# A change to a kernel

A Trainium2 kernel in raw Bass. Each change is traced through the code before it is run; then its result is given, and at the end why.

## The inputs

The reference program's inputs, by name, type and shape:

~~~text
x: float32 [2, 1024, 256]
ctx_1024: float32 [2, 64, 256]
L0_attn_W_in: float32 [256, 64]
L0_attn_b_in: float32 [64]
L0_attn_W_gate: float32 [256, 256]
L0_attn_b_gate: float32 [256]
L0_attn_W_out: float32 [256, 256]
L0_attn_b_out: float32 [256]
L0_attn_A: float32 [64, 64]
L0_attn_Bm: float32 [64, 64]
L0_attn_C: float32 [256, 64]
L0_attn_D: float32 [256, 64]
L0_xattn_Wq: float32 [256, 256]
L0_xattn_bq: float32 [256]
L0_xattn_Wk: float32 [256, 256]
L0_xattn_bk: float32 [256]
L0_xattn_Wv: float32 [256, 256]
L0_xattn_bv: float32 [256]
L0_xattn_Wo: float32 [256, 256]
L0_xattn_bo: float32 [256]
L0_ffn_Wr: float32 [256, 8]
L0_ffn_br: float32 [8]
L0_ffn_W_up: float32 [4, 256, 682]
L0_ffn_b_up: float32 [4, 682]
L0_ffn_W_down: float32 [8, 682, 256]
L0_ffn_b_down: float32 [8, 256]
~~~

## The kernel

This version passes the check below. Parts that the changes do not touch are left out, as marked.

~~~python
from contextlib import ExitStack
import concourse.bass as bass
from concourse import mybir
def decoder_block(
    nc, x, ctx, w_in, b_in, w_gate, b_gate, w_out, b_out, a_mat, b_mat, c_mat, d_mat,
    wq, bq, wk, bk, wv, bv, wo, bo, wr, br, w_up, b_up, w_down, b_down, out,
):
    F32, F32R, BF16 = mybir.dt.float32, mybir.dt.float32r, mybir.dt.bfloat16
    F16 = mybir.dt.float16
    I32, U32 = mybir.dt.int32, mybir.dt.uint32
    I16 = mybir.dt.int16
    ALU, ACT, AX = mybir.AluOpType, mybir.ActivationFunctionType, mybir.AxisListType
    B, T, D = x.shape
    P = 128
    KC = D // P
    TOK = B * T
    L = 8
    CH = T // L
# ... lines 19 to 21 left out
    TPB = BLK // P
    NS = w_in.shape[1]
# ... lines 24 to 26 left out
    PR = HD // 2
    E = wr.shape[1]
# ... lines 29 to 45 left out
    PAIR = 2
    PAIRS = E // PAIR
    PR_ROWS = 16 * PAIR
# ... lines 49 to 57 left out
    LEVELS = [1 << k for k in range(7)]
    SOFTMAX_AT = (slice(0, NT - TPB), slice(NT - TPB, NT))
    es = ExitStack()
    with es:
# ... lines 62 to 66 left out
        def place(name, shape, dt, at=None):
# ... lines 68 to 80 left out
        ident = place("ident", [P, P], F32)
# ... lines 82 to 144 left out
        HU = place("HU", [P, TOK], F32)
# ... lines 146 to 160 left out
        W1 = place("W1", [P, D], F32)
# ... lines 162 to 167 left out
        PW = place("PW", [NS, L + 1, NS], F32, offset_of["ATT"])
        PB = place("PB", [NS, 6, NS], F32, end_of["PW"])
        TW = place("TW", [NS, 9, NS], F32)
        HS = place("HS", [NS, B, CH + 1], F32)
# ... lines 172 to 182 left out
        def staged(name, shape, dt=F32):
            t = place(name, shape, dt, stage[0])
            stage[0] = end_of[name]
            assert stage[0] <= end_of["PT0"]
            return t
        win_s = staged("win_s", [P, KC, P])
        wg_s = staged("wg_s", [P, KC, D])
# ... lines 190 to 196 stand in the diff
        ctx_s = staged("ctx_s", [P, D])
        ctd_s = staged("ctd_s", [P, KC, B, 2, SE])
        kt_s = staged("kt_s", [P, KC, B * SE])
        kf_s = staged("kf_s", [P, KC, B, 2, SE])
        kh_s = staged("kh_s", [P, KC, B, 2, SE], F32R)
        kl_s = staged("kl_s", [P, KC, B, 2, SE], F32R)
        sel_s = staged("sel_s", [32, PR, 2, SE])
# ... lines 204 to 258 left out
        bank = [es.enter_context(nc.psum_tensor(f"bank{k}", [P, 512], F32)) for k in range(8)]
        step_table = bank[7][:, 256:256 + 8 * ROUNDS].rearrange("p (r j) -> p r j", j=8)
        high_part = bank[7][:, 384:385].bitcast(I32)
        low_bits = bank[7][:, 0:P]
        ident_e = bank[7][:, 392:392 + E]
        def sem(name):
            return es.enter_context(nc.semaphore(name))
        filled = [sem(f"filled{k}") for k in range(8)]
        moved = [sem(f"moved{k}") for k in range(8)]
# ... lines 268 to 272 left out
        def block_of(g, stage):
            t = g - LAG.get(stage, 0)
# ... lines 275 to 283 left out
        def product(name, k):
            turn_of[name] = (k, uses[k])
            uses[k] += 1
        POWERS = [1 << k for k in range(9)]
# ... lines 288 to 292 left out
        for n in range(NB):
            if n + 1 < NB:
                xt_products(n + 1)
            product(("u", n), 2 + n % 2)
            product(("pw", POWERS[n]), 4)
            product(("tw", POWERS[n]), 5)
# ... lines 299 to 325 stand in the diff
            if k in KT_AT:
                product(("kt", KT_AT[k]), KT_AT[k])
            if k in V_AT:
# ... lines 329 to 336 left out
        product(("gate", 3), GATE_BANKS[3])
        y_products(1)
        for g in UNITS:
# ... lines 340 to 350 left out
            for q in GATE_UNITS.get(g, ()):
                product(("gate", q), GATE_BANKS[q])
# ... lines 353 to 398 left out
        for step in expert_steps:
# ... lines 400 to 405 left out
            if step[0] == "dn":
                for h in range(2):
                    product(step + (h,), 3 + h)
        for q in range(NT // 2):
            product(("sum", q), (5, 6, 0, 1, 2, 7)[q % 6])
        def bank_of(name):
            return bank[turn_of[name][0]]
        def wait_filled(eng, name):
            k, u = turn_of[name]
            eng.wait_ge(filled[k], u + 1)
        def wait_moved(eng, name):
            k, u = turn_of[name]
            eng.wait_ge(moved[k], u + 1)
# ... lines 419 to 429 left out
        def sem_filled(name):
            return filled[turn_of[name][0]]
        def sem_moved(name):
            return moved[turn_of[name][0]]
        def added(t):
            q, i = divmod(t, 2)
            return Y[:, t, :] if q < BY_PE else bank_of(("sum", q))[:, i * D:(i + 1) * D]
        x_in = [sem(f"x_in{n}") for n in range(NB)]
        ab_in, cd_in, win_in, wg_in, wout_in, wq_in, wo_in = [
            sem(n) for n in ("ab_in", "cd_in", "win_in", "wg_in", "wout_in", "wq_in", "wo_in")]
        b_in_in = sem("b_in_in")
        kv_in, bias1_in, bias2_in = sem("kv_in"), sem("bias1_in"), sem("bias2_in")
        ident_made, pool_consts = sem("ident_made"), sem("pool_consts")
        ones_made = sem("ones_made")
        head_masks, masks_made = sem("head_masks"), sem("masks_made")
        win_zero, mx_made, starts_zero = sem("win_zero"), sem("mx_made"), sem("starts_zero")
# ... lines 446 to 452 stand in the diff
        KS_IN = 16 * 3 * (PR // KC)
        ln_stats, ln_var, ln_pool, ln_scale = sem("ln_stats"), sem("ln_var"), sem("ln_pool"), sem("ln_scale")
        ln3_shift, ln1_out, ln2_out = sem("ln3_shift"), sem("ln1_out"), sem("ln2_out")
# ... lines 456 to 484 left out
        dve_step, act_step, pool_step = sem("dve_step"), sem("act_step"), sem("pool_step")
        def chain(eng, s):
            count = [0]
            def link(ins):
                count[0] += 1
                ins.then_inc(s, 1)
                eng.wait_ge(s, count[0])
# ... lines 492 to 496 left out
        def _(sp):
# ... lines 498 to 503 left out
            sp.dma_start(cd_s[:, :, 0:NS], c_mat.rearrange("(c p) n -> p c n", p=P)).then_inc(cd_in, 16)
            sp.dma_start(cd_s[:, :, NS:P], d_mat.rearrange("(c p) n -> p c n", p=P)).then_inc(cd_in, 16)
            sp.dma_start(wg_s[:], w_gate.rearrange("(c p) n -> p c n", p=P)).then_inc(wg_in, 16)
            with nc.allow_non_contiguous_dma(reason="short bias columns"):
                sp.dma_start(b_gate_c[:], b_gate.rearrange("(c p) -> p c", p=P)).then_inc(bias1_in, 16)
                sp.dma_start(b_out_all[:], b_out.rearrange("(a n) -> a n", a=1).to_broadcast([P, D]))\
                    .then_inc(bias1_in, 16)
                sp.dma_start(bq_c[:], bq.rearrange("(c p) -> p c", p=P)).then_inc(bias1_in, 16)
# ... lines 512 to 542 left out
            for n in range(NB):
# ... lines 544 to 548 left out
                else:
                    sp.wait_ge(ks_in, KS_IN)
                    sp.wait_ge(km_made, 4)
                    sp.wait_ge(w_lo, 3)
# ... lines 553 to 620 left out
        def _(pool):
            link = chain(pool, pool_step)
            pool.memset(win_s[:, :, 0:NS], 0.0).then_inc(win_zero, 1)
            pool.wait_ge(win_zero, 1)
            pool.memset(ones_b[:], 1.0).then_inc(ones_made, 1)
            link(pool.memset(ident[:], 0.0))
            pool.affine_select(out=ident[:], in_=ident[:], compare_op=ALU.not_equal, fill=1.0,
                               base=0, pattern=[[-1, P]], channel_multiplier=1).then_inc(ident_made, 1)
            pool.wait_ge(ident_made, 1)
            link(pool.memset(mx_s[NS:P, 0:NS], 0.0))
            pool.tensor_copy(mx_s[NS:P, NS:P], ident[NS:P, NS:P]).then_inc(mx_made, 1)
            pool.wait_ge(mx_made, 1)
            link(pool.memset(HU[0:NS, :].rearrange("p (b i c) -> p b i c", b=B, i=L)[:, :, 0, :], 0.0))
            pool.memset(HS[:, :, 0:1], 0.0).then_inc(starts_zero, 1)
# ... lines 635 to 646 left out
            link(pool.memset(reset_g[:, :, 0:1], 0.0))
            link(pool.memset(reset_e[:], 1.0))
            link(pool.memset(reset_e[:, :, 0:1], 0.0))
# ... lines 650 to 655 stand in the diff
            link(pool.memset(VB[0:SE, :, :, 0, DK:DK + 1], 1.0))
            pool.memset(VB[SE:P, :, :, 1, DK:DK + 1], 1.0).then_inc(vb_init, 1)
            pool.wait_ge(vb_init, 2)
            link(pool.memset(sel_s[:], 0.0))
# ... lines 660 to 675 left out
            pool.wait_ge(w_lo, 3)
            pool.wait_ge(bias1_in, 16 * 3)
# ... lines 678 to 694 left out
            def scale(k, width=1, shifted=True):
                at = slice(k, k + width)
                pool.wait_ge(ln_var, k + width)
                link(pool.tensor_scalar(var_eps[:, at].unsqueeze(2), mean_var[:, at, 1:2], EPS, None, ALU.add))
                pool.tensor_tensor(rstd[:, at], var_eps[:, at], neg_half[:, 0:width], ALU.pow).then_inc(ln_pool, 1)
# ... lines 700 to 768 left out
        @block.scalar
        def _(act):
            link = chain(act, act_step)
# ... lines 772 to 779 stand in the diff
                act.wait_ge(arrived, 16)
                act.activation(w[0][:], src[:], ACT.Copy).then_inc(w_hi, 1)
            whole(WIN, win_s, win_in)
            def x_high(n):
                for c in range(KC):
                    wait_filled(act, ("xt", n, c))
                    act.activation(XH[:, n, c], bank_of(("xt", n, c))[:], ACT.Copy).then_inc(xh_made, 1)
            x_high(0)
            for n in range(NB):
# ... lines 789 to 793 left out
                act.activation(HU[NS:P, n * BLK:(n + 1) * BLK], bank_of(("u", n))[NS:P, :], ACT.Identity,
                               bias=b_in_c[NS:P, :]).then_inc(sem_moved(("u", n)), 1)
                m = POWERS[n]
                wait_filled(act, ("tw", m))
                act.activation(TW[:, n + 1, :], bank[5][0:NS, 0:NS], ACT.Copy).then_inc(moved[5], 1)
                if n == 1:
                    whole(WG, wg_s, wg_in)
            whole(WO, wo_s, wo_in)
            def gate_out(g):
                n, c = g // 2, g % 2
# ... lines 804 to 817 stand in the diff
                    for c in range(KC):
# ... lines 819 to 836 stand in the diff
                    act.activation(kt_s[:, c], bank[c][:, 0:B * SE], ACT.Identity, bias=bk_c[:, c:c + 1])\
                        .then_inc(moved[c], 1)
                if k == 2:
                    wait_moved(act, ("kt", 0))
                    wait_moved(act, ("kt", 1))
                    got = kt_s[:].rearrange("p c (b s) -> p c b s", b=B)
                    for h in range(2):
                        act.activation(kf_s[:, :, :, h, :], got, ACT.Copy, scale=half_mask[:, h:h + 1])\
                            .then_inc(kf_made, 1)
                if k == 3:
                    act.wait_ge(kf_made, 2)
                    act.activation(kh_s[:], kf_s[:], ACT.Copy).then_inc(kh_made, 1)
            gate_out(3)
# ... lines 850 to 855 left out
            def exps(m, j):
# ... lines 857 to 865 left out
                act.activation(PT[m % 2][:, j, :], bank_of(("sc", m, j))[:], ACT.Exp, scale=SCALE)\
                    .then_inc(sem_moved(("sc", m, j)), 1)
            def down_high(e, part=None):
# ... lines 869 to 872 left out
                for p, (f, n) in enumerate(((0, 2), (2, 2), (4, 1)) if part is not None else ((0, FC - 1),)):
                    if part in (None, p):
                        act.activation(WDH[:, e % 3, f:f + n], WDR[:, e % 2, f:f + n], ACT.Copy)
# ... lines 876 to 878 left out
            def up_high(g, part=None, half=None):
# ... lines 880 to 885 left out
                if part is None:
                    act.activation(WUH[:, g % 2], WUR[:, g % 2], ACT.Copy).then_inc(wu_hi, 1)
# ... lines 888 to 895 left out
            for g in UNITS:
                n = block_of(g, "x1t")
                if n is not None:
                    for c in range(KC):
                        wait_filled(act, ("x1t", n, c))
                        if n >= 2:
                            wait_filled(act, ("gate", 2 * n))
                            wait_filled(act, ("gate", 2 * n + 1))
                        act.activation(X1[n][:, c], bank[c][:], ACT.Copy).then_inc(moved[c], 1)
# ... lines 905 to 908 left out
                for half in range(2):
# ... lines 910 to 912 left out
                    if half == 0 and block_of(g, "nmt") is not None:
# ... lines 914 to 917 left out
                        if n == 0:
                            act.wait_ge(ks_in, KS_IN)
                            act.wait_ge(km_made, 4)
                            act.wait_ge(w_lo, 3)
                        elif n >= 2:
                            wait_filled(act, ("sc", n - 2, 1))
                        act.activation(QS[KQ:P, n % 2, 0, :], bank[0][0:32, :], ACT.Copy).then_inc(qm_made, 1)
                        act.activation(NMT[0:32, n % 2, :], bank[0][0:32, :], ACT.Copy).then_inc(moved[0], 1)
# ... lines 926 to 937 left out
                if live(g, "att"):
# ... lines 939 to 942 left out
                    act.activation(ATH[:, t % 2], bank_of(("att", t))[:, 0:D], ACT.Copy).then_inc(ath_made, 1)
                n = batch_of(g, 0)
                if n is not None:
# ... lines 946 to 948 left out
                    act.activation(LGT[:], bank_of(("lg", n))[:, 0:P], ACT.Copy).then_inc(sem_moved(("lg", n)), 1)
                if live(g, "x2t"):
# ... lines 951 to 954 left out
                    act.activation(X2T[:, t % TPB, :], bank_of(("x2t", t))[:, 0:D], ACT.Copy)\
                        .then_inc(sem_moved(("x2t", t)), 1)
# ... lines 957 to 965 left out
            act.activation(X[:, :, D:RW], S2[:], ACT.Copy).then_inc(routed_made, 1)
# ... lines 967 to 990 left out
            def middle_high(e, p):
# ... lines 992 to 1003 left out
                if p < FPAIRS - 1:
                    act.activation(MH[:, e % 4, 2 * p:2 * p + 2], mid, ACT.Copy).then_inc(mh_made, 1)
# ... lines 1006 to 1009 left out
            for step in expert_steps:
                e = step[1]
                if step[0] == "gt":
                    if e == 0:
                        wait_filled(act, "first_rows")
                        act.activation(FTH[:, 0, :, 0:P], bank_of("first_rows")[:, 0:TOP].rearrange("p (c n) -> p c n", c=KC),
                                       ACT.Copy).then_inc(fth_made, 1)
                    wait_filled(act, step)
                    if e >= 4:
                        wait_filled(act, ("up", e - 4, FPAIRS - 1))
                    got = bank_of(step)[:, :].rearrange("p (c n) -> p c n", c=KC)
                    at = slice(P if e == 0 else 0, TOP)
                    act.activation(FTH[:, e % 4, :, at], got[:, :, at], ACT.Copy).then_inc(fth_made, 1)
# ... lines 1023 to 1059 left out
        def _(pe):
            order = [0] * 8
            def turn(name):
                k, u = turn_of[name]
                assert order[k] == u, name
                order[k] += 1
                if u:
                    pe.wait_ge(moved[k], u)
                return bank[k]
# ... lines 1069 to 1077 left out
            def keep_busy(b, n):
                for _ in range(n):
                    pe.matmul(bank[b][:, :], ones_b[:], ones_b[:].unsqueeze(1).to_broadcast([P, 4, P]),
                              start=True, stop=True)
            ALLP = slice(None)
            def power(m):
                l = POWERS.index(m)
                o = turn(("pw", m))
                width = m if m <= L // 2 else 1
                pe.wait_ge(tw1_made, 1)
                if m > 1:
                    wait_moved(pe, ("tw", m // 2))
# ... lines 1090 to 1096 stand in the diff
            def x_transposed(n):
                pe.wait_ge(x_in[n], 16)
                for c in range(KC):
                    o = turn(("xt", n, c))
                    for s in range(TPB):
                        last = pe.transpose(o[:, s * P:(s + 1) * P], X[:, TPB * n + s, c * P:(c + 1) * P], ident[:])
                    last.then_inc(sem_filled(("xt", n, c)), 1)
# ... lines 1104 to 1106 left out
            x_transposed(0)
            for n in range(NB):
                if n + 1 < NB:
                    x_transposed(n + 1)
# ... lines 1111 to 1117 stand in the diff
                wait_moved(pe, ("xt", n, 0))
                wait_moved(pe, ("xt", n, 1))
                split_matmuls(o[:, :], [
                    (both(WIN, ALLP, c, ALLP), (XH[:, n, c], XL[:, n, c])) for c in range(KC)
                ]).then_inc(sem_filled(("u", n)), 1)
                power(POWERS[n])
            def scan_constants():
                pe.wait_ge(cd_in, 32)
                o = turn("cd")
                for c in range(KC):
                    last = pe.transpose(o[:, c * P:(c + 1) * P], cd_s[:, c, :], ident[:])
                last.then_inc(filled[0], 1)
                pe.wait_ge(kv_in, 80)
                o = turn("ctx")
                for c in range(KC):
                    last = pe.transpose(o[:, c * P:(c + 1) * P], ctx_s[:, c * P:(c + 1) * P], ident[:])
                last.then_inc(filled[1], 1)
            def output_weight():
                o = turn("w1")
                wait_moved(pe, "cd")
                pe.wait_ge(mx_made, 1)
                pe.matmul(o[:, 0:D], mx_s[:], cdt_s[:], start=True, stop=True).then_inc(filled[3], 1)
            hu4 = HU[:].rearrange("p (b i c) -> p b i c", b=B, i=L)
# ... lines 1141 to 1143 left out
            def gate_half(g, half):
                n, m = g // 2, g % 2
                o = turn(("gate", g)) if half == 0 else bank_of(("gate", g))
                c = half
                for a, b in ((0, 0), (0, 1), (1, 0)):
                    last = pe.matmul(o[:, :], WG[a][:, c, m * P:(m + 1) * P], (XH, XL)[b][:, n, c],
# ... lines 1150 to 1182 stand in the diff
                    m = KT_AT[k]
                    o = turn(("kt", m))
                    wait_moved(pe, "ctx")
# ... lines 1186 to 1188 left out
                    last.then_inc(filled[m], 1)
                if k in V_AT:
# ... lines 1191 to 1195 left out
                    last.then_inc(filled[4 + b], 1)
            wait_moved(pe, ("carry", len(LEVELS) - 1))
            for q in range(4):
                o = turn(("cor", q))
                for i in range(2 * q, 2 * q + 2):
                    if i:
                        last = pe.matmul(o[0:NS, (i % 2) * B * CH:(i % 2 + 1) * B * CH], PW[:, i, :], HS[:, :, 0:CH],
                                         start=True, stop=True)
                last.then_inc(sem_filled(("cor", q)), 1)
            wait_moved(pe, "w1")
            pe.wait_ge(w_lo, 3)
            pe.wait_ge(wout_in, 16)
            pe.wait_ge(wq_in, 16)
            def state_output(n):
                pe.wait_ge(h_start, 1)
                wait_moved(pe, ("cor", 2 * (n % 2)))
                wait_moved(pe, ("cor", 2 * (n % 2) + 1))
                for c in range(KC):
                    o = turn(("y", n, c))
                    pe.matmul(o[:, :], W1[:, c * P:(c + 1) * P], HU[:, n * BLK:(n + 1) * BLK], start=True, stop=True)\
                        .then_inc(sem_filled(("y", n, c)), 1)
            state_output(0)
            gate_half(3, 0)
            gate_half(3, 1)
            state_output(1)
            def mixer_out(t):
# ... lines 1222 to 1228 left out
                last.then_inc(sem_filled(("z1", t)), 1)
            def transposed(n):
                pe.wait_ge(ln1_out, TPB * (n + 1))
                for c in range(KC):
# ... lines 1233 to 1235 left out
                    last.then_inc(filled[c], 1)
            def queries(n, c):
# ... lines 1238 to 1242 left out
                last.then_inc(sem_filled(("q", n, c)), 1)
            def high_scores(t, c):
# ... lines 1245 to 1250 left out
                pe.matmul(o[:, :], QH[:, n % 2, c, s * P:(s + 1) * P],
                          KM[:, n // 2, c].rearrange("p h k -> p (h k)"), start=True, stop=True)\
                    .then_inc(sem_filled(("mx", t, c)), 1)
            def maxima_transposed(n):
# ... lines 1255 to 1259 left out
                last.then_inc(filled[0], 1)
            def scores(m, j):
# ... lines 1262 to 1271 left out
                pe.matmul(o[:, :], KS[:, j, m // 2, :], QS[:, r, j, :], start=True, stop=True)\
                    .then_inc(sem_filled(("sc", m, j)), 1)
            def weighted(t, half):
# ... lines 1275 to 1284 left out
                if half == 1:
                    last.then_inc(sem_filled(("pv", t)), 1)
            def attention_transposed(t):
# ... lines 1288 to 1291 left out
                last.then_inc(sem_filled(("att", t)), 1)
            def attention_out(t):
# ... lines 1294 to 1297 left out
                ]).then_inc(sem_filled(("z2", t)), 1)
            def x2_transposed(t):
# ... lines 1300 to 1303 left out
                last.then_inc(sem_filled(("x2t", t)), 1)
            def router_sums():
                pe.wait_ge(bias2_in, 16 * (6 + NG))
                pe.wait_ge(pool_consts, 1)
# ... lines 1308 to 1310 left out
                last.then_inc(sem_filled("wrm"), 1)
            def logits(n, parts):
# ... lines 1313 to 1320 left out
                if TPB - 1 in parts:
                    last.then_inc(sem_filled(("lg", n)), 1)
            def logits_transposed(n):
                o = turn(("lgt", n))
                wait_moved(pe, ("lg", n))
                pe.transpose(o[:, 0:P], LGT[:], ident[:]).then_inc(sem_filled(("lgt", n)), 1)
# ... lines 1327 to 1371 left out
            pe.transpose(o[:, 0:P], S2[:].rearrange("p t e -> p (t e)"), ident[:]).then_inc(filled[0], 1)
            pe.wait_ge(masks_made, 1)
            for r in range(ROUNDS):
# ... lines 1375 to 1378 left out
                pe.matmul(o[:, 0:3], same_expert[:], cnt[:, r, :], start=False, stop=True)\
                    .then_inc(sem_filled(("tot", r)), 1)
            pe.wait_ge(rt_made, 1)
            o = turn("thr")
            pe.matmul(o[:, 0:E], ones_f[:], rt[:], start=True, stop=True).then_inc(filled[3], 1)
# ... lines 1384 to 1390 left out
            pe.matmul(o[:, 0:P], ident_b[:], flat(cig), start=False, stop=True).then_inc(filled[4], 1)
# ... lines 1392 to 1400 left out
            pe.matmul(o[:, 0:P], ident_b[:], flat(cie), start=False, stop=True).then_inc(filled[5], 1)
            def slot_numbers(k):
# ... lines 1403 to 1407 left out
                last.then_inc(sem_filled(("ids", k)), 1)
            def row_numbers(k):
# ... lines 1410 to 1414 left out
                last.then_inc(sem_filled(("idx", k)), 1)
# ... lines 1416 to 1425 left out
            def tokens(e):
                if e == 0:
# ... lines 1428 to 1431 left out
                    last.then_inc(sem_filled("first_rows"), 1)
# ... lines 1433 to 1438 left out
                last.then_inc(sem_filled(("gt", e)), 1)
            def up(e, p):
# ... lines 1441 to 1465 left out
                last.then_inc(sem_filled(("up", e, p)), 1)
            def down(e):
                pe.wait_ge(wd_hi, e + 1)
                wait_down_low(pe, e)
                for h, p in ((0, 0), (1, 0), (0, 1), (0, 2), (1, 1), (1, 2)):
# ... lines 1471 to 1474 left out
                    for f in range(2 * p, 2 * p + 2):
# ... lines 1476 to 1479 left out
                        else:
                            pe.matmul(o[:, 0:D], ML[:, e % 4, f, cols], WDL[:, e % 3, f], start=False, stop=True)\
                                .then_inc(filled[3 + h], 1)
# ... lines 1483 to 1488 left out
            def row_products(q, h):
# ... lines 1490 to 1495 left out
                if h == 1 and q < BY_PE:
                    last.then_inc(sem_filled(("sum", q)), 1)
            def loaded_sum(q):
# ... lines 1499 to 1502 left out
                last.then_inc(sem_filled(("sum", q)), 1)
# ... lines 1504 to 1516 left out
        def _(dve):
            link = chain(dve, dve_step)
            def low(w, src, n):
                dve.wait_ge(w_hi, n)
                dve.tensor_tensor(w[1][:], src[:], w[0][:].bitcast(F32), ALU.subtract).then_inc(w_lo, 1)
            low(WIN, win_s, 1)
            def x_low(n):
                for c in range(KC):
                    dve.wait_ge(xh_made, KC * n + c + 1)
                    dve.tensor_tensor(XL[:, n, c], bank_of(("xt", n, c))[:], XH[:, n, c].bitcast(F32), ALU.subtract)\
                        .then_inc(sem_moved(("xt", n, c)), 1)
            def head_rows():
                dve.wait_ge(pool_consts, 1)
# ... lines 1530 to 1539 left out
            dve.tensor_copy(mx_s[0:NS, :], bank[3][0:NS, 0:P]).then_inc(moved[3], 1)
            wait_moved(dve, "ab")
            dve.tensor_copy(TW[:, 0, :], mx_s[0:NS, 0:NS]).then_inc(tw1_made, 1)
            for n in range(NB):
                if n + 1 < NB:
                    x_low(n + 1)
                if n == 1:
                    head_rows()
                m = POWERS[n]
# ... lines 1549 to 1554 stand in the diff
            def masks(part):
                if part == 0:
                    for k, (sh, m) in ((2, (0, 7)), (3, (0, 1)), (4, (1, 7)), (5, (4, 1))):
                        dve.tensor_scalar(pbits[:, k:k + 1], pidx[:], sh, m, ALU.logical_shift_right,
# ... lines 1559 to 1562 left out
                if part == 1:
                    dve.tensor_copy(pf[:, 2:6], pbits[:, 2:6])
                    link(dve.tensor_copy(ident_b[:], ident[:]))
                    dve.tensor_scalar(taken_b[:], ident[:], -float(FAR), None, ALU.mult)
                if part == 3:
                    for b in range(B):
                        dve.tensor_scalar(chunk_start[:, b:b + 1], pf[:, 6:7], float(L), float(b * T), ALU.mult,
# ... lines 1570 to 1589 left out
                    a, b, sh = ((1, 2, 2), (2, 4, 4), (4, 8, 8), (8, ROUNDS, 16))[part - 6]
                    link(dve.tensor_scalar(steps[:, a:b, :], steps[:, 0:b - a, :], 2.0 ** -sh, None, ALU.mult))
                if part == 9:
                    for a, b in ((0, HIGH_ROUNDS), (HIGH_ROUNDS, ROUNDS)):
# ... lines 1594 to 1623 stand in the diff
                    dve.wait_ge(vb_init, 2)
                    dve.wait_ge(kv_in, 80)
                    got, bias = [w.rearrange("p (j h d) -> p j h d", j=PR, h=2) for w in (bank[4 + b][:, 0:D], bv_all[:])]
                    dve.tensor_tensor(VB[0:SE, b, :, 0, 0:DK], got[0:SE, :, 0, :], bias[0:SE, :, 0, :], ALU.add)\
                        .then_inc(vb_made, 1)
                    dve.tensor_tensor(VB[SE:P, b, :, 1, 0:DK], got[SE:P, :, 1, :], bias[SE:P, :, 1, :], ALU.add)\
# ... lines 1630 to 1635 stand in the diff
                i0 = 1 if q == 0 else 0
                to = hu4[:, :, 2 * q + i0:2 * q + 2, :]
                got = bank_of(name)[0:NS, :].rearrange("p (i b c) -> p b i c", i=2, b=B)[:, :, i0:, :]
                dve.tensor_tensor(to, to, got, ALU.add).then_inc(sem_moved(name), 1)
            def gated(n):
                for c in range(KC):
                    wait_filled(dve, ("y", n, c))
                    wait_moved(dve, ("gate", 2 * n + c))
                    dve.tensor_tensor(G[:, n, c], bank_of(("y", n, c))[:], G[:, n, c], ALU.mult)\
                        .then_inc(sem_moved(("y", n, c)), 1)
            gated(0)
            gated(1)
            def add(which, t, name):
# ... lines 1649 to 1652 left out
                dve.tensor_tensor(r, bank_of(name)[:, 0:D], r, ALU.add).then_inc(sem_moved(name), 1)
# ... lines 1654 to 1661 left out
            def maxima(t, c):
# ... lines 1663 to 1665 left out
                dve.tensor_reduce(NMF[:, t % 2, c * half:(c + 1) * half],
                                  bank_of(name)[:].rearrange("p (h k) -> p h k", k=SE), AX.X, ALU.max,
                                  negate=True).then_inc(sem_moved(name), 1)
# ... lines 1669 to 1682 left out
            def biased(n):
# ... lines 1684 to 1686 left out
                got = bank_of(("lgt", n))[:, 0:P].rearrange("p (s e) -> p s e", s=TPB)[:, :, 0:E]
# ... lines 1688 to 1692 left out
                dve.tensor_tensor(to, to, br_all[:].unsqueeze(1).to_broadcast([P, TPB, E]), ALU.add)\
                    .then_inc(sem_moved(("lgt", n)), 1)
            def centred():
                wait_filled(dve, "wrm")
                dve.scalar_tensor_tensor(wr_s[:], bank_of("wrm")[:, 0:32].unsqueeze(1).to_broadcast([P, KC, 32]), -1.0 / D,
                                         wr_s[:], ALU.mult, ALU.add).then_inc(sem_moved("wrm"), 1)
# ... lines 1699 to 1717 left out
            def attended(t):
# ... lines 1719 to 1721 left out
                dve.tensor_tensor(ATT[:, t % TPB, :].rearrange("p (h d) -> p h d", d=DK), weighted_sums(t)[:, :, 0:DK],
                                  REC[:, t % 2, :].unsqueeze(2).to_broadcast([P, HD, DK]), ALU.mult)\
                    .then_inc(sem_moved(("pv", t)), 1)
            for g in UNITS:
# ... lines 1726 to 1754 left out
                for c in range(KC):
                    n = block_of(g - c, "q")
                    if n is not None:
                        dve.wait_ge(q_hi, KC * n + c + 1)
                        dve.scalar_tensor_tensor(QL[:, n % 2, c], bank_of(("q", n, c))[:], bq_c[:, c:c + 1],
                                                 QH[:, n % 2, c].bitcast(F32), ALU.add, ALU.subtract)\
                            .then_inc(sem_moved(("q", n, c)), 1)
                if live(g, "att"):
                    t = g - LAG["att"]
                    dve.wait_ge(ath_made, t + 1)
                    dve.tensor_tensor(ATL[:, t % 2].rearrange("p c k -> p (c k)"), bank_of(("att", t))[:, 0:D],
                                      ATH[:, t % 2].rearrange("p c k -> p (c k)").bitcast(F32), ALU.subtract)\
                        .then_inc(sem_moved(("att", t)), 1)
# ... lines 1768 to 1807 left out
            for r in range(ROUNDS):
# ... lines 1809 to 1815 left out
                if r == 0:
                    dve.tensor_scalar(bits[:, 1], found, 0xFFFF, None, ALU.bitwise_and).then_inc(moved[0], 1)
# ... lines 1818 to 1830 left out
                dve.scalar_tensor_tensor(junk_n[:], bank_of(name)[:, 0:3], TOP - 0.5, steps[:, r, 0:3], ALU.is_ge,
                                         ALU.mult, accum_out=back[:, r:r + 1]).then_inc(sem_moved(name), 1)
# ... lines 1833 to 1842 left out
            dve.tensor_tensor(ge[:], probs, limit, ALU.is_ge).then_inc(moved[3], 1)
# ... lines 1844 to 1849 left out
            dve.tensor_scalar(flat(slot_g), bank[4][:, 0:P], FAR - 1.0, None, ALU.add).then_inc(moved[4], 1)
# ... lines 1851 to 1874 left out
            def by_slot(k):
                rows = slice(0, PR_ROWS)
                wait_filled(dve, ("ids", k))
                got = bank_of(("ids", k))[rows, 0:PR_ROWS].rearrange("p (l e) -> p e l", e=PAIR)
# ... lines 1879 to 1926 left out
            for step in expert_steps:
                e = step[1]
                if step[0] == "gt":
                    got = bank_of(step)[:, :].rearrange("p (c n) -> p c n", c=KC)
# ... lines 1931 to 2029 left out
~~~

## The check

Each version is built for the chip and then run in the instruction-level simulator with its race detector on. The run must end, and the outputs must be finite and agree with the reference within bounds. A version can fail by a data race, a semaphore race, a deadlock, NaN or inf, wrong values, a read of memory that it has not written, or a refusal by the build. The simulator fills memory that was never written with NaN and refuses most reads of bytes that still belong to an earlier tile.

## Change 1, to the kernel above

~~~diff
--- before.py
+++ after.py
@@ -190,7 +190,9 @@
         wo_s = staged("wo_s", [P, KC, D])
         wk_s = staged("wk_s", [P, KC, D])
         wv_s = staged("wv_s", [P, KC, D])
-        ab_s = staged("ab_s", [P, NS])
+        ab2_s = staged("ab2_s", [P, P])
+        ab_s = ab2_s[:, 0:NS]
+        zb_s = staged("zb_s", [P, P])
         mx_s = staged("mx_s", [P, P])
         cd_s = staged("cd_s", [P, KC, P])
         cdt_s = staged("cdt_s", [P, D])
@@ -299,27 +301,24 @@
         product("cd", 0)
         product("ctx", 1)
         product("w1", 3)
-        STEP_GATES = {0: [(0, 0)], 6: [(0, 1)], 7: [(1, 0)]}
-        CARRY_GATES = {4: [(1, 1)], 5: [(2, 0)], 6: [(2, 1)]}
+        CARRY_GATES = {0: [(0, 0)], 1: [(0, 1)], 4: [(1, 0)], 5: [(1, 1)], 6: [(2, 0), (2, 1)]}
         TABLES_AT = {19: (0, 1), 20: (3, 2), 21: (4,), 22: (5, 6), 23: (7, 8), 24: (9,)}
         GATE_UNITS = {-1: (4, 5), 2: (6,), 3: (7,)}
         GATE_BANKS = (2, 3, 2, 4, 2, 3, 4, 5)
         Y_BANKS = ((2, 3), (2, 3), (4, 5), (4, 5))
         Q_BANK = 1
-        POWER_AT = {i: POWERS[3 + i] for i in range(1, 6)}
-        for i in range(L):
-            product(("step", i), 6 + i % 2)
-            for q, half in STEP_GATES.get(i, ()):
-                if half == 0:
-                    product(("gate", q), GATE_BANKS[q])
-            if i in POWER_AT:
-                product(("pw", POWER_AT[i]), 4)
-                if POWER_AT[i] < 256:
-                    product(("tw", POWER_AT[i]), 5)
+        POWER_AT = {j: POWERS[4 + j] for j in range(L // 2)}
+        POWER_LAST = 0
+        for j in range(L // 2):
+            product(("step", j), 6 + j % 2)
+            product(("pw", POWER_AT[j]), 4)
+            product(("tw", POWER_AT[j]), 5)
         KT_AT = {0: 0, 1: 1}
         V_AT = {2: 0, 3: 1}
         for k in range(len(LEVELS)):
             product(("carry", k), 6 + k % 2)
+            if k == POWER_LAST:
+                product(("pw", POWERS[-1]), 4)
             for q, half in CARRY_GATES.get(k, ()):
                 if half == 0:
                     product(("gate", q), GATE_BANKS[q])
@@ -446,7 +445,7 @@
         w_hi, w_lo = sem("w_hi"), sem("w_lo")
         xh_made, xb_added = sem("xh_made"), sem("xb_added")
         tw1_made = sem("tw1_made")
-        h_start = sem("h_start")
+        h_start, odd_out, zb_made = sem("h_start"), sem("odd_out"), sem("zb_made")
         km_made = sem("km_made")
         kf_made, kh_made, kl_made, ks_in, sel_made, vb_made, vb_init = [
             sem(n) for n in ("kf_made", "kh_made", "kl_made", "ks_in", "sel_made", "vb_made", "vb_init")]
@@ -650,6 +649,9 @@
             link(pool.memset(wr_s[:, :, E:32], 0.0))
             link(pool.memset(ones_r[:].bitcast(F32), 1.0))
             pool.memset(ones_f[:], 1.0).then_inc(pool_consts, 1)
+            pool.memset(zb_s[NS:P, 0:NS], 0.0).then_inc(zb_made, 1)
+            pool.wait_ge(ab_in, 48)
+            pool.tensor_copy(zb_s[NS:P, NS:P], ab2_s[NS:P, 0:NS]).then_inc(zb_made, 1)
             pool.wait_ge(pool_consts, 1)
             pool.memset(VB[:], 0.0).then_inc(vb_init, 1)
             pool.wait_ge(vb_init, 1)
@@ -772,8 +774,8 @@
             with nc.allow_non_contiguous_dma(reason="short bias columns"):
                 act.wait_ge(win_zero, 1)
                 act.dma_start(win_s[:, :, NS:P], w_in.rearrange("(c p) n -> p c n", p=P)).then_inc(win_in, 16)
-                act.dma_start(ab_s[0:NS, :], a_mat).then_inc(ab_in, 16)
-                act.dma_start(ab_s[NS:P, :], b_mat).then_inc(ab_in, 16)
+                act.dma_start(ab2_s[0:NS, 0:NS], a_mat).then_inc(ab_in, 16)
+                act.dma_start(ab2_s[NS:P, 0:NS], b_mat).then_inc(ab_in, 16)
                 act.dma_start(PW[:, 1, :], a_mat).then_inc(ab_in, 16)
                 act.dma_start(b_in_c[NS:P, :], b_in.rearrange("(p a) -> p a", a=1)).then_inc(b_in_in, 16)
             def whole(w, src, arrived):
@@ -804,14 +806,16 @@
                 wait_filled(act, ("gate", g))
                 act.activation(G[:, n, c], bank_of(("gate", g))[:], ACT.Sigmoid,
                                bias=b_gate_c[:, c:c + 1]).then_inc(sem_moved(("gate", g)), 1)
-            for i in range(L):
-                if POWER_AT.get(i, 256) < 256:
-                    m = POWER_AT[i]
-                    wait_filled(act, ("tw", m))
-                    act.activation(TW[:, 4 + i, :], bank[5][0:NS, 0:NS], ACT.Copy).then_inc(moved[5], 1)
-                if i == 0:
-                    act.wait_ge(bias1_in, 16 * 3)
-                if i == 1:
+            hu4 = HU[0:NS, :].rearrange("p (b i c) -> p b i c", b=B, i=L)
+            for j in range(L // 2):
+                name = ("step", j)
+                wait_filled(act, name)
+                act.activation(hu4[:, :, 2 * j + 1, :], bank_of(name)[0:NS, 0:B * CH].rearrange("p (b c) -> p b c", b=B),
+                               ACT.Copy).then_inc(odd_out, 1)
+                m = POWER_AT[j]
+                wait_filled(act, ("tw", m))
+                act.activation(TW[:, 5 + j, :], bank[5][0:NS, 0:NS], ACT.Copy).then_inc(moved[5], 1)
+                if j == 1:
                     wait_filled(act, "cd")
                     act.activation(cdt_s[:], bank[0][:, 0:D], ACT.Copy).then_inc(moved[0], 1)
                     wait_filled(act, "ctx")
@@ -819,18 +823,16 @@
                         got = bank[1][:, c * P:(c + 1) * P].rearrange("p (b s) -> p b s", b=B)
                         last = act.activation(ctd_s[:, c], got.unsqueeze(2).to_broadcast([P, B, 2, SE]), ACT.Copy)
                     last.then_inc(moved[1], 1)
-                if i == 4:
-                    wait_filled(act, "w1")
-                    act.activation(W1[:], bank[3][:, 0:D], ACT.Copy).then_inc(moved[3], 1)
-                for q, half in STEP_GATES.get(i, ()):
-                    if half == 1:
-                        gate_out(q)
+            act.wait_ge(bias1_in, 16 * 3)
             act.wait_ge(kv_in, 80)
             act.wait_ge(head_masks, 1)
             for k in range(len(LEVELS)):
                 for q, half in CARRY_GATES.get(k, ()):
                     if half == 1:
                         gate_out(q)
+                if k == 2:
+                    wait_filled(act, "w1")
+                    act.activation(W1[:], bank[3][:, 0:D], ACT.Copy).then_inc(moved[3], 1)
                 if k in KT_AT:
                     c = KT_AT[k]
                     wait_filled(act, ("kt", c))
@@ -1090,7 +1092,10 @@
                     wait_moved(pe, ("pw", m // 2))
                 rhs = PW[:, 1:m + 1, :] if m < L else (PW[:, L, :] if m == L else PB[:, l - 4, :])
                 own = PW[:, m, :] if m <= L else PB[:, l - 4, :]
-                pe.matmul(o[0:NS, 0:width * NS], TW[:, l, :], rhs, start=True, stop=True).then_inc(filled[4], 1)
+                if m == 1:
+                    pe.matmul(o[:, 0:NS], mx_s[0:NS, :], rhs, start=True, stop=True).then_inc(filled[4], 1)
+                else:
+                    pe.matmul(o[0:NS, 0:width * NS], TW[:, l, :], rhs, start=True, stop=True).then_inc(filled[4], 1)
                 if m < 256:
                     o = turn(("tw", m))
                     pe.matmul(o[0:NS, 0:NS], own, TW[:, l, :], start=True, stop=True).then_inc(filled[5], 1)
@@ -1111,7 +1116,7 @@
                 if n == 0:
                     pe.wait_ge(ab_in, 48)
                     o = turn("ab")
-                    pe.transpose(o[0:NS, 0:P], ab_s[:, :], ident[:]).then_inc(filled[3], 1)
+                    pe.transpose(o[0:NS, 0:P], ab_s, ident[:]).then_inc(filled[3], 1)
                     pe.wait_ge(w_hi, 1)
                     pe.wait_ge(w_lo, 1)
                 o = turn(("u", n))
@@ -1150,33 +1155,39 @@
                                      start=(half == 0 and (a, b) == (0, 0)), stop=(half == 1 and (a, b) == (1, 0)))
                 if half == 1:
                     last.then_inc(sem_filled(("gate", g)), 1)
-            for i in range(L):
-                o = turn(("step", i))
-                if i:
-                    wait_moved(pe, ("step", i - 1))
-                pe.matmul(o[0:NS, 0:B * CH], ab_s[:], hu4[:, :, i, :], start=True, stop=True)\
-                    .then_inc(sem_filled(("step", i)), 1)
-                if i == 0:
-                    pe.wait_ge(w_hi, 2)
-                    pe.wait_ge(w_lo, 2)
-                if i == 1:
+            pe.wait_ge(zb_made, 2)
+            pe.wait_ge(w_hi, 2)
+            for j in range(L // 2):
+                o = turn(("step", j))
+                if j > 1:
+                    pe.wait_ge(odd_out, j - 1)
+                states = o[:, 0:B * CH]
+                pe.matmul(states, zb_s[NS:P, :], hu4[NS:P, :, 2 * j + 1, :], start=True, stop=False)
+                if j:
+                    wait_moved(pe, ("step", j - 1))
+                pe.matmul(states, ab2_s[:], hu4[:, :, 2 * j, :], start=False, stop=True)\
+                    .then_inc(sem_filled(("step", j)), 1)
+                power(POWER_AT[j])
+                if j == 1:
                     scan_constants()
-                if i == 3:
-                    output_weight()
-                for q, half in STEP_GATES.get(i, ()):
-                    gate_half(q, half)
-                if i in POWER_AT:
-                    power(POWER_AT[i])
             for k, d in enumerate(LEVELS):
                 o = turn(("carry", k))
                 if k:
                     wait_moved(pe, ("carry", k - 1))
                 else:
-                    wait_moved(pe, ("step", L - 1))
-                    wait_moved(pe, ("pw", 256))
+                    wait_moved(pe, ("step", L // 2 - 1))
+                if k < 2:
+                    pe.wait_ge(odd_out, L // 2 - 1 + k)
+                if k == len(LEVELS) - 1:
+                    wait_moved(pe, ("pw", POWERS[-1]))
                 own = PW[:, L, :] if k == 0 else PB[:, k - 1, :]
                 pe.matmul(o[0:NS, 0:B * (CH - d)], own, HS[:, :, 1:1 + CH - d], start=True, stop=True)\
                     .then_inc(sem_filled(("carry", k)), 1)
+                if k == POWER_LAST:
+                    power(POWERS[-1])
+                    pe.wait_ge(w_lo, 2)
+                if k == 2:
+                    output_weight()
                 for q, half in CARRY_GATES.get(k, ()):
                     gate_half(q, half)
                 if k in KT_AT:
@@ -1549,6 +1560,8 @@
                 wait_filled(dve, ("pw", m))
                 width = m if m < L else 1
                 to = PW[:, m + 1:2 * m + 1, :] if m < L else PB[:, 0:1, :]
+                if m == 1:
+                    dve.tensor_copy(ab2_s[:, NS:P], bank[4][:, 0:NS])
                 dve.tensor_copy(to, bank[4][0:NS, 0:width * NS].rearrange("p (k n) -> p k n", n=NS))\
                     .then_inc(moved[4], 1)
             low(WG, wg_s, 2)
@@ -1594,30 +1607,30 @@
                         to = steps[:, a:b, 3:5]
                         link(dve.tensor_scalar(to, to, UNIT[a] / 2, None, ALU.add))
                     dve.tensor_scalar(junk_m[:], col_f[:, 0:1], 0.0, None, ALU.mult).then_inc(masks_made, 1)
-            def between_steps(i):
-                if i == 3:
+            hu4 = HU[0:NS, :].rearrange("p (b i c) -> p b i c", b=B, i=L)
+            for j in range(L // 2):
+                name = ("step", j)
+                wait_filled(dve, name)
+                got = bank_of(name)[NS:P, 0:B * CH].rearrange("p (b c) -> p b c", b=B)
+                dst = hu4[:, :, 2 * j + 2, :] if 2 * j + 2 < L else HS[:, :, 1:CH + 1]
+                dve.tensor_copy(dst, got).then_inc(sem_moved(name), 1)
+                wait_filled(dve, ("pw", POWER_AT[j]))
+                dve.tensor_copy(PB[:, j + 1, :], bank[4][0:NS, 0:NS]).then_inc(moved[4], 1)
+                if j == L // 2 - 1:
                     low(WO, wo_s, 3)
-            hu4 = HU[0:NS, :].rearrange("p (b i c) -> p b i c", b=B, i=L)
-            for i in range(L):
-                name = ("step", i)
-                wait_filled(dve, name)
-                got = bank_of(name)[0:NS, 0:B * CH].rearrange("p (b c) -> p b c", b=B)
-                dst = hu4[:, :, i + 1, :] if i + 1 < L else HS[:, :, 1:CH + 1]
-                dve.tensor_copy(dst, got).then_inc(sem_moved(name), 1)
-                if i in POWER_AT:
-                    wait_filled(dve, ("pw", POWER_AT[i]))
-                    dve.tensor_copy(PB[:, i, :], bank[4][0:NS, 0:NS]).then_inc(moved[4], 1)
-                between_steps(i)
             for k, d in enumerate(LEVELS):
                 name = ("carry", k)
                 wait_filled(dve, name)
                 if k == 0:
-                    wait_moved(dve, ("step", L - 1))
+                    wait_moved(dve, ("step", L // 2 - 1))
                 else:
                     wait_moved(dve, ("carry", k - 1))
                 dve.tensor_tensor(HS[:, :, 1 + d:CH + 1], HS[:, :, 1 + d:CH + 1],
                                   bank_of(name)[0:NS, 0:B * (CH - d)].rearrange("p (b c) -> p b c", b=B), ALU.add)\
                     .then_inc(sem_moved(name), 1)
+                if k == POWER_LAST:
+                    wait_filled(dve, ("pw", POWERS[-1]))
+                    dve.tensor_copy(PB[:, L // 2 + 1, :], bank[4][0:NS, 0:NS]).then_inc(moved[4], 1)
                 if k in V_AT:
                     b = V_AT[k]
                     wait_filled(dve, ("v", b))
@@ -1630,6 +1643,7 @@
                         .then_inc(moved[4 + b], 1)
             wait_moved(dve, ("carry", len(LEVELS) - 1))
             dve.tensor_copy(hu4[:, :, 0, :], HS[:, :, 0:CH]).then_inc(h_start, 1)
+            dve.wait_ge(odd_out, L // 2)
             for q in range(4):
                 name = ("cor", q)
                 wait_filled(dve, name)
~~~

### Trace

1. The hunks in order.
- Staging: `ab_s` becomes the left half of a new `ab2_s` [P, P]; `zb_s` [P, P] is new.
- Product order: 4 steps (banks 6, 7, 6, 7), each with `pw` (bank 4) and `tw` (bank 5); `pw` 256 and gates 0 to 2 move to the carry loop.
- Semaphores `odd_out`, `zb_made`.
- Pool: memset and copy into `zb_s[NS:P]`.
- ACT DMAs renamed to `ab2_s[:, 0:NS]`.
- ACT step loop: copies bank partitions 0:NS to odd slots of `hu4`, `TW[:, 5 + j]`; `w1` moves to k == 2.
- PE `power(1)` writes `o[:, 0:NS]` from `mx_s[0:NS, :]`.
- PE transpose takes `ab_s`.
- PE steps: two matmuls each; new waits in steps and carry.
- DVE: copy of bank 4 into `ab2_s[:, NS:P]`; even slots from partitions NS:P; `PB[:, j + 1]`, `PB[:, 5]`; `wait_ge(odd_out, 4)`.

2. Sizes. `ab_s` [P, NS] holds A in 0:NS and B in NS:P, and `ab2_s[:, NS:P]` takes NS columns, so NS = 64. The old `POWER_AT` starts at `POWERS[4]` = 16, and the n loop covers `POWERS[n]`, so NB = 4. `staged` grows by 256 + 512 bytes per partition against `end_of["PT0"]`; the sizes are in left-out lines, and the total cannot be formed.

3. Arithmetic. The old step is `ab_s.T @ [h; u]` = Aᵀh + Bᵀu. `mx_s[0:NS, :]` is the transpose [Aᵀ | Bᵀ]. `power(1)` gives `mx_s[0:NS,:].T @ PW[:,1]` = [A·A; B·A], so `ab2_s` = [[A, A²], [B, BA]]. Output partitions 0:64 give h(2j+1). Partitions 64:128 give (A²)ᵀh + (BA)ᵀu(2j), and `zb_s[NS:P]` = [0 | B] adds Bᵀu(2j+1): h(2j+2). Both matmuls cover all four quadrants, with `start=True` on the first only. `TW[:, 5..8]` fits 9 slots and `PB[:, 1..5]` fits 6. The values are right.

4. Writers of `ab2_s[:, NS:P]`. The DVE copy carries no increment. The following copy increments `moved[4]`, and `power(2)` waits `wait_moved(pe, ("pw", 1))` long before step 0. Does that cover the earlier copy? The Trainium skill, "PSUM — Partial Sum Buffer", gives the VectorE queue as strict FIFO, and the increment fires on the later instruction's completion. This is a small doubt only, for the read of bank 4 as well. `mx_s[0:NS]` is covered through `wait_moved(dve, "ab")` and `tw1_made`. `zb_s[NS:P]` is read after `zb_made` = 2, and its two Pool writes touch disjoint columns.

5. One bank, two readers. ACT reads `bank_of(name)[0:NS, ...]` (quadrants 0, 1) while DVE reads `[NS:P, ...]` (quadrants 2, 3). The same page reports different quadrants of one bank running clean. Reuse: step 2 overwrites bank 6 after `moved[6]` (DVE) and `odd_out >= 1` (ACT step 0); step 3 needs `odd_out >= 2`; carry 0 (bank 6) needs 3, carry 1 (bank 7) needs 4. Each count matches the last ACT reader of that bank.

6. `HU` hazards. Step j reads `hu4[NS:P, :, 2j+1]` and slot 2j on all partitions; ACT writes slot 2j+1 on 0:NS, disjoint. Slot 2j on 0:NS comes from DVE, under `wait_moved(pe, ("step", j - 1))`. The first matmul of step 0 reads u written by ACT in the n loop. For n = 3, ACT copies u then `TW`, but `turn(("step", 0))` waits on `moved[6]` only. The printed step loop has no wait on `moved[3]` for ("u", 3) before step 0; lines 1141 to 1143, just after `hu4`, are left out and may hold it. The old step 0 had no such wait in its loop either, so no wait was removed here. The correction adds on DVE follow `dve.wait_ge(odd_out, L // 2)`.

7. Powers. `power(16)` reads `PB[:, 0]` and `TW[:, 4]` under the waits for m // 2 = 8. `power(32..256)` likewise. `power(256)` at k = 0 reads `PB[:, 4]` (from `pw` 128) and `TW[:, 8]`. The removed `wait_moved(pe, ("pw", 256))` covered all of `PB`. Now carry k reads `PB[:, k-1]`: k = 1 to 5 read slots 0 to 4, covered by the wait on `pw` 128 inside `power(256)`; k = 6 reads slot 5 under the new wait. Carry 0 reads `PW[:, 8]`, long covered.

8. Turn order, `assert order[k] == u`. Bank 2: u0, u2, gate 0 (k = 0), gate 2 (k = 6). Bank 3: "ab", u1, u3, "w1" (PE at k = 2), gate 1 (k = 4): "w1" is declared first and issued first. Bank 4: `pw` 16..128, 256 at k = 0, then v at k = 2. Bank 5: `tw` to 128, v at k = 3. Banks 0, 1: "cd", "ctx", then kt. The PE order agrees with the declarations.

9. Counts on `moved[3]`: ACT copies W1 at k = 2 (turn 3) and gate 1 at k = 5 (turn 4); PE gate 1 waits for 4, which only the W1 copy can give. `moved[2]`: gate 0 out at k = 1, gate 2 starts at k = 6 and is evacuated at k = 6. `w_lo` = 2 is waited before the first `gate_half`; `w_hi` = 2 earlier. `zb_made` and `odd_out` each have one incrementing engine. `zb_made` is waited only at 2, and `odd_out` increments come each behind its own `wait_filled`.

10. Deadlock. ACT order: kt 0 at k = 0; gate 0, kt 1 at k = 1; W1, then `kf_s` at k = 2; PE issues gate half then kt in the same order. ACT step j waits `tw` of `POWER_AT[j]`, issued right after step j; PE step j+2 needs `odd_out` from step j, given before that wait. "cd" follows `power(32)`, and ACT waits for it after `tw` 32. DVE `low(WO, wo_s, 3)` needs `w_hi` = 3, given by `whole(WO, ...)` ahead of the ACT steps. Pool waits `ab_in` 48 (DMAs from ACT's start); `win_zero` precedes it. Pool lines 635 to 646 are left out, so a Pool wait there on later work cannot be seen. No cycle appears in the printed lines.

11. Staging lifetime. The staged area is reused after `ks_in`, `km_made`, `w_lo` waits, which follow the kt products, later on PE than the last reads of `ab2_s` and `zb_s`. `output_weight` at k = 2 reads `mx_s`, `cdt_s` after kt 1; what orders their overwrite lies in left-out lines.

12. Legality. `zb_s[NS:P]` and `hu4[NS:P]` both start at partition 64, as "TensorE: Matmul & The Clock Gate" in the Trainium skill requires of a row tile. The second matmul spans all 128 rows into the same bank; the collision warning concerns different row tiles of one tiling mode, and these two share array rows 64:128. The DVE copy moves PSUM partitions 64:128 to SBUF 0:64 with a single input, both starts quadrant-aligned; the Trainium skill does not say more on 64-partition shifts.

13. Weighing. No printed line gives a certain fault. Possible ones, in order: a bank conflict flagged between the ACT and DVE reads or the two row tilings; the uncounted copy into `ab2_s`; late staging reads at k = 2; a staging overflow. The riskiest new access is the ACT read of the step bank before reuse, closed by `pe.wait_ge(odd_out, j - 1)` and `pe.wait_ge(odd_out, L // 2 - 1 + k)`. The forecast is a pass, with a data race as the likeliest failure.

Verdict before the run: it passes the check (chance of passing: 62 in 100).

### Result

The version failed with a data race.

~~~text
RaceCondition: Serialization hazard (Pool instruction with Q7 core 4 writing SBUF partitions 64-79 then Pool instruction with Q7 core 0 writing SBUF partitions 64-79): the earlier instruction is Pool instruction #36 and engine Pool is only synchronized with Pool instructions through #35 when the current instruction issues; two Q7 cores both reading, or both writing, the same 16 SBUF partitions at the same time can corrupt data and hang the Pool engine (seen on trn2 hardware). Make the Pool engine wait for the earlier instruction's completion before it issues the current one.
Earlier instruction:
I-512 :  PL Memset wait:S[pool_step]>=25 out=[dt.float32@ones_f_50_set:[[128, 128], [1, 128]]] mode=Const constant=1065353216  update:S[pool_consts]++1
Current instruction:
I-513 :  PL Memset out=[dt.float32@zb_s_158_set+8192:[[128, 64], [1, 64]]] mode=Const constant=0  update:S[zb_made]++1
~~~

## Trying a fix

The message names two adjacent Pool writes of partitions 64-79: the earlier `pool.memset(ones_f[:], 1.0)`, by Q7 core 4, and the current `pool.memset(zb_s[NS:P, 0:NS], 0.0)`, by core 0. Cores are counted from an operand's start partition: 0 for `ones_f`, 64 for `zb_s`. Pool is synchronized only through #35 and the earlier write is #36, because the added lines come before `pool.wait_ge(pool_consts, 1)`. A repair has to supply that completion before the first `zb_s` write, so the wait moves up. The same slip returns after the `zb_s` copy: core 0 writes 64-79 there, and `pool.memset(VB[:], 0.0)` has core 4 write them with no wait on that copy. A Pool wait for `zb_made` at 2 closes it. The two `zb_s` writes share one start partition, hence the same cores.

~~~diff
--- before.py
+++ after.py
@@ -650,8 +650,9 @@
             link(pool.memset(ones_r[:].bitcast(F32), 1.0))
             pool.memset(ones_f[:], 1.0).then_inc(pool_consts, 1)
+            pool.wait_ge(pool_consts, 1)
             pool.memset(zb_s[NS:P, 0:NS], 0.0).then_inc(zb_made, 1)
             pool.wait_ge(ab_in, 48)
             pool.tensor_copy(zb_s[NS:P, NS:P], ab2_s[NS:P, 0:NS]).then_inc(zb_made, 1)
-            pool.wait_ge(pool_consts, 1)
+            pool.wait_ge(zb_made, 2)
             pool.memset(VB[:], 0.0).then_inc(vb_init, 1)
             pool.wait_ge(vb_init, 1)
~~~

`pool_consts` at 1 proves the `ones_f` memset complete before core 0 touches partitions 64-79, and `zb_made` at 2 proves both `zb_s` writes complete before the `VB` memset. Both awaited increments are earlier on Pool, so no cycle arises. The remaining risk is a second fault that the early stop hid, in the step banks read by ACT and DVE, in the shared staging, or in a left-out wait. A pass is more likely than not. Chance of passing: 77 in 100.

The patched version passed the check.

The pass confirms the patched Pool order in the simulator; it was not run on a chip. The patch cures the fault and keeps the two-step scan whole. The first wait is only moved. The added wait at 2 gives up an overlap of the `zb_s` copy with `pool.memset(VB[:], 0.0)`, which the core rule asks for; no run tested that second wait alone, so its need is read from the code, not proven.

## Why change 1 failed

The message supplies the deciding rule: two Q7 cores must not both write, or both read, the same 16 partitions at the same time, and here the two writes go to different tensors. The Trainium skill, "GPSIMD Engine Reference", agrees that consecutive Pool instructions are no barrier between cores. Before the change, `pool.wait_ge(pool_consts, 1)` stood directly behind the `ones_f` memset and protected what followed. The message reports corruption and Pool hangs seen on trn2.

The trace in hindsight. Step 4 dismissed the Pool hunk with "its two Pool writes touch disjoint columns". It compared the new instructions only with each other and by bytes. Their shared start partition makes that pair safe between cores, but no step looked at their neighbours, the `ones_f` and `VB` memsets; step 10 read the Pool waits for deadlock only.

The hunk showed the fault: the inserted lines separate the `ones_f` memset from its wait. Printed Pool code elsewhere orders such a move to partition 64: `pool.wait_ge(ident_made, 1)` precedes `link(pool.memset(mx_s[NS:P, 0:NS], 0.0))`.

Step 13 was therefore wrong with "No printed line gives a certain fault". Step 1 also slips on a detail that does not bear on the failure: gate 2 and the second half of gate 1 already stood in the old `CARRY_GATES`, so only gate 0 and the first half of gate 1 moved to the carry loop. The counts of steps 5 and 9 hold on recount. Three other doubts of step 13 (two engines reading one step bank, the uncounted copy into `ab2_s`, staging reads at k = 2) lie outside the Pool repair; the patched version passed in the simulator with those lines as they were, which settles nothing for the chip.

To carry over. When Pool instructions are inserted into a Pool stream, check whether they land between an instruction and the wait on its completion. Check each against the Pool instructions before it whose completion Pool has not yet waited for, and check the later ones against it in the same way. Among the pairs to look for are those that both write, or both read, the same 16 partitions from different cores, as with start partitions 0 and 64 here, even when the tensors are unrelated.
